# A change to a kernel

A Trainium2 kernel in Tile for eight cores. Each change is traced through the code before it is run; then its result is given, and at the end why.

## The inputs

From the reference program:

~~~python
kernel_name = 'mk_macaron_d1_jaxref_r4_af0282'
~~~

The reference program's inputs, by name, type and shape, before any split over the cores:

~~~text
L0_attn_X: bfloat16 [4, 512, 512]
L0_attn_ln_w: bfloat16 [512]
L0_attn_ln_b: bfloat16 [512]
L0_attn_W_in: bfloat16 [512, 1536]
L0_attn_W_out: bfloat16 [512, 512]
L0_ffn_gate_w: bfloat16 [512, 64]
L0_ffn_bias: bfloat16 [64]
L0_ffn_w_gate: bfloat16 [64, 512, 192]
L0_ffn_w_up: bfloat16 [64, 512, 192]
L0_ffn_w_down: bfloat16 [64, 192, 512]
L0_ffn_ws_gate: bfloat16 [512, 192]
L0_ffn_ws_up: bfloat16 [512, 192]
L0_ffn_ws_down: bfloat16 [192, 512]
~~~

## The kernel

This version passes the check below.

~~~python
import numpy as np
import concourse.bass as bass
from concourse import mybir
from concourse.kernels.custom_comms.operand import DstId, remote_transfer
from concourse.libnrt import (
    TRN2_NUM_CORES_PER_NODE,
    PhysicalAddress,
    get_dma_mask_from_physical,
    logical_to_physical_core_id,
)
A = mybir.AluOpType
AF = mybir.ActivationFunctionType
AX = mybir.AxisListType
BF = mybir.dt.bfloat16
F32 = mybir.dt.float32
F16 = mybir.dt.float16
I32 = mybir.dt.int32
U32 = mybir.dt.uint32
ALL = [list(range(8))]
M8 = ("core_a", "core_b", "hbm")
def input_shard_spec():
    return {
        "L0_attn_X": (("core_a", "core_b"), "hbm", None),
        "L0_ffn_w_gate": (M8, None, None),
        "L0_ffn_w_up": (M8, None, None),
        "L0_ffn_w_down": (M8, None, None),
    }
def _consts():
    p = np.arange(128)
    ident = np.eye(128)
    upper = (p[:, None] < p[None, :]).astype(np.float64)
    ones = np.ones((128, 128))
    i = np.arange(16)
    tok = (1 + 2 * p[:, None, None] + (256 * (i // 2) + i % 2)[None, :, None] + np.zeros((1, 1, 8))).reshape(128, 128)
    S = np.zeros((128, 8, 8, 12))
    for hi in range(12):
        for e in range(8):
            for lo in range(8):
                S[hi * 8 + e, lo, lo, hi] = 1
    S = S.reshape(128, 768)
    diag = np.zeros((128, 8))
    for hi in range(12):
        for e in range(8):
            diag[hi * 8 + e, e] = 1
    return np.concatenate([ident, upper, ones, tok, S, diag], 1).astype(np.float16)
def _rope():
    inv = 1.0 / 10000.0 ** (np.arange(0, 16, 2) / 16.0)
    ang = np.arange(512)[:, None] * inv[None, :]
    cos = np.repeat(np.cos(ang), 2, axis=1)
    sin = np.stack([-np.sin(ang), np.sin(ang)], axis=-1).reshape(512, 16)
    tab = np.concatenate([cos, sin], 1)
    return np.concatenate([tab, tab / np.sqrt(32.0)], 0).astype(np.float32)
def _partners():
    plans = []
    for slot in range(2):
        phys = [logical_to_physical_core_id(lg, slot, trn_type="TRN2") for lg in range(TRN2_NUM_CORES_PER_NODE)]
        plans.append({phys[lg]: phys[lg ^ 1] for lg in range(TRN2_NUM_CORES_PER_NODE)})
    assert plans[0] == plans[1]
    for a, b in plans[0].items():
        assert a // 8 == b // 8 and get_dma_mask_from_physical(a, b) == 0xFFFF
    return plans[0]
def _pair_swap(tc, dst, src, stream):
    partner = _partners()
    with tc.collective(replica_groups=ALL, shared_outs=[dst], sems=2, stream=stream) as cc:
        passed = cc.remote_sem_update_broadcast(cc.sems[1]).ins
        for arm in tc.SwitchCoreId([mybir.EngineType.Pool], n=TRN2_NUM_CORES_PER_NODE):
            pa = PhysicalAddress.from_phys(partner[arm.pa.phys])
            cc.remote_dma_fused([remote_transfer(dst_ids=[DstId(rid=pa.rid, pnc=pa.pnc)], dma_engine_mask=0xFFFF,
                                                 remote_sem=cc.sems[0].sem, src=src, dst=dst)])
        cc.wait_inc(cc.sems[0], 16, acquire=[dst])
        cc.wait_inc(cc.sems[1], passed.remote_sem_inc(), acquire=[dst])
def _to_first(tc, cc, sems, dst, src):
    for arm in tc.SwitchCoreId([mybir.EngineType.Pool], n=2 * TRN2_NUM_CORES_PER_NODE):
        r = arm.logical % 8
        chip = [logical_to_physical_core_id(arm.logical - r + k, arm.node_id_4, trn_type="TRN2") for k in range(8)]
        assert chip[r] == arm.pa.phys
        masks = [get_dma_mask_from_physical(p, chip[0]) for p in chip]
        for sem, d, x in zip(sems, dst, src):
            if r:
                pa = PhysicalAddress.from_phys(chip[0])
                cc.remote_dma_fused([remote_transfer(dst_ids=[DstId(rid=pa.rid, pnc=pa.pnc)], dma_engine_mask=masks[r],
                                                     remote_sem=sem.sem, src=x, dst=d[:, r])])
            else:
                cc.wait_inc(sem, sum(bin(m).count("1") for m in masks[1:]), acquire=[d])
def kernel(tc, ins, outs):
    nc = tc.nc
    X = ins["L0_attn_X"].rearrange("b s d -> (b s) d")
    out = outs[0].rearrange("b s d -> (b s) d")
    pid = nc.partition_id()
    cst_d = nc.inline_tensor(_consts(), name="cst_tab")
    identb_d = nc.inline_tensor(np.eye(128).astype(mybir.dt.np(BF)), name="identb_tab")
    rope_d = nc.inline_tensor(_rope(), name="rope_tab")
    with (
        tc.manual_schedule(engines={mybir.EngineType.SP, mybir.EngineType.Pool, mybir.EngineType.DVE}),
        tc.sbuf_pool(name="w", bufs=1) as wp,
        tc.sbuf_pool(name="act", bufs=1) as ap,
        tc.sbuf_pool(name="work", bufs=2) as wk,
        tc.tile_pool(name="dram", bufs=1, space=bass.MemoryType.DRAM) as dp,
    ):
        x0b = ap.tile([128, 2, 512], BF, name="x0b")
        xv = X.rearrange("(p t) d -> p t d", t=2)
        identb = wp.tile([128, 128], BF, name="identb")
        nc.sync.dma_start(out=x0b[:, 0], in_=xv[:, 0])
        nc.scalar.dma_start(out=x0b[:, 1], in_=xv[:, 1])
        nc.sync.dma_start(out=identb[:], in_=identb_d[:, :])
        cst = wp.tile([128, 4 * 128 + 768 + 8], F16, name="cst")
        nc.scalar.dma_start(out=cst[:], in_=cst_d[:, :])
        ident = cst[:, 0:128]
        upper = cst[:, 128:256]
        ones = cst[:, 256:384]
        tokc = cst[:, 384:512]
        Ssel = cst[0:96, 512:1280].rearrange("p (l s) -> p l s", l=8)
        diag = cst[0:96, 1280:1288]
        gw = wp.tile([128, 4, 64], BF, name="gw")
        nc.sync.dma_start(out=gw[:], in_=ins["L0_ffn_gate_w"].rearrange("(p c) e -> p c e", c=4))
        biasb = wp.tile([128, 64], BF, name="biasb")
        nc.sync.dma_start(out=biasb[:], in_=ins["L0_ffn_bias"][:].unsqueeze(0).broadcast_to([128, 64]))
        wsg = wp.tile([128, 4, 192], BF, name="wsg")
        wsu = wp.tile([128, 4, 192], BF, name="wsu")
        wsd = wp.tile([96, 2, 512], BF, name="wsd")
        nc.sync.dma_start(out=wsg[:], in_=ins["L0_ffn_ws_gate"].rearrange("(p c) f -> p c f", c=4))
        nc.sync.dma_start(out=wsu[:], in_=ins["L0_ffn_ws_up"].rearrange("(p c) f -> p c f", c=4))
        nc.sync.dma_start(out=wsd[:], in_=ins["L0_ffn_ws_down"].rearrange("(p c) d -> p c d", c=2))
        lnwb = wp.tile([128, 2, 4], BF, name="lnwb")
        nc.sync.dma_start(out=lnwb[:, 0], in_=ins["L0_attn_ln_w"].rearrange("(p c) -> p c", c=4))
        nc.sync.dma_start(out=lnwb[:, 1], in_=ins["L0_attn_ln_b"].rearrange("(p c) -> p c", c=4))
        wg = [wp.tile([128, 4, 192], BF, name=f"wg{e}") for e in range(8)]
        wu = [wp.tile([128, 4, 192], BF, name=f"wu{e}") for e in range(8)]
        wd = [wp.tile([128, 2, 512], BF, name=f"wd{e}") for e in range(8)]
        wgv = ins["L0_ffn_w_gate"].rearrange("e (p c) f -> e p c f", c=4)
        wuv = ins["L0_ffn_w_up"].rearrange("e (p c) f -> e p c f", c=4)
        wdv = ins["L0_ffn_w_down"].rearrange("e (p c) d -> e p c d", c=2)
        zt = wp.tile([128, 512], F16, name="zt")
        nc.gpsimd.memset(zt[:], 0.0)
        ybuf = {f: dp.tile([2240, 512], F16, name=f"y{f}") for f in "12"}
        paced = []
        def load(out, in_, pace=5, after=None):
            d = nc.sync.dma_start(out=out, in_=in_)
            if after is not None:
                tc.add_manual_dep(d.ins, after.ins.name, mybir.DependencyInfo(mybir.DependencyClass.Sync, mybir.DependencyReason.DATA), reason="hold back")
            if pace:
                if len(paced) >= pace:
                    tc.add_manual_dep(d.ins, paced[-pace], mybir.DependencyInfo(mybir.DependencyClass.Sync, mybir.DependencyReason.DATA), reason="pace")
                paced.append(d.ins.name)
        def load_expert(e, after=None):
            pace = 5 if e else 0
            load(wg[e][:], wgv[e], pace, after)
            load(wu[e][:], wuv[e], pace)
            load(wd[e][0:96], wdv[e], pace)
        def zero(f, h):
            y = ybuf[f]
            load(y[256 * h:256 * h + 256].rearrange("(p q) d -> p q d", q=2), zt[:].unsqueeze(1).broadcast_to([128, 2, 512]), 4)
            if h == 7:
                load(y[2048:2240].rearrange("(p q) d -> p q d", q=2), zt[0:96].unsqueeze(1).broadcast_to([96, 2, 512]), 4)
        load_expert(0)
        win = wp.tile([128, 4, 1536], BF, name="win")
        wout = wp.tile([128, 4, 512], BF, name="wout")
        ropeK = wp.tile([128, 2, 32], F32, name="ropeK")
        Qm = wp.tile([128, 4, 4, 256], F16, name="Qm")
        hz = [wp.tile([128, 2, 96], F16, name=f"hz{k}") for k in range(3)]
        ropeQ = wp.tile([128, 2, 32], F32, name="ropeQ")
        def load_win(k, after):
            load(win[:, :, k * 512:(k + 1) * 512], ins["L0_attn_W_in"].rearrange("(p c) f -> p c f", c=4)[:, :, k * 512:(k + 1) * 512], after=after)
        def load_attn(after):
            load(ropeK[:], rope_d[bass.ds((pid % 2) * 256, 256), :].rearrange("(p t) f -> p t f", t=2))
            load(ropeQ[:], rope_d[bass.ds((pid % 2) * 256 + 512, 256), :].rearrange("(p t) f -> p t f", t=2))
            load_win(0, after)
            load_win(2, None)
            wv = ins["L0_attn_W_out"].rearrange("(c p) d -> p c d", p=128)
            for h in range(2):
                load(wout[:, 2 * h:2 * h + 2], wv[:, 2 * h:2 * h + 2])
        iotaHi = wp.tile([128, 1, 12, 8], F16, name="iotaHi")
        iotaLo = wp.tile([128, 8, 128], F16, name="iotaLo")
        dumi = wp.tile([96, 8], F32, name="dumi")
        mhalf = wp.tile([128, 4], F32, name="mhalf")
        nc.vector.memset(mhalf[:], -0.5)
        bias = wp.tile([128, 1, 64], F32, name="bias")
        bmin = wp.tile([128, 1], F32, name="bmin")
        lnw = wp.tile([128, 2, 4], F32, name="lnw")
        fins = ap.tile([128, 2, 8, 512], BF, name="fins")
        wgu = [fins[:, 0, e].rearrange("p (c k) -> p c k", c=4) for e in range(8)]
        def reload(e):
            load(wd[e][:, 0], ins["L0_ffn_w_down"][e, 0:128])
            load(wd[e][:, 1], ins["L0_ffn_w_down"][e, 64:192])
            load(wgu[e][:, :, 64:128], wgv[e, :, :, 128:192])
            load(wgu[e][:, :, 0:64], wuv[e, :, :, 128:192])
        dum = wp.tile([1, 4], F32, name="dum")
        nc.vector.memset(dum[:], 0.0)
        def table(func, dep=None):
            nc.scalar.activation(dum[0:1, 1:2], dum[0:1, 0:1] if dep is None else dep, func, scale=0.0)
        table(AF.Silu)
        v3 = lambda a: a.rearrange("p (g e) -> p g e", e=8)
        class Front:
            def __init__(f, tag):
                f.tag = tag
                f.raw = tag == "1"
                if f.raw:
                    f.lgs = wk.tile([128, 2, 64], F32, name="lgs", tag="lgs")
                    f.csum = wk.tile([128, 64], F32, name="csum", tag="csum")
                f.xh = ap.tile([128, 2, 512], F16, name="xh" + tag, tag="xh")
                f.th = wk.tile([128, 2, 64], F32, name="th", tag="th")
                f.st = wk.tile([128, 2, 6], F32, name="st" + tag, tag="st")
                f.mv = ap.tile([128, 2, 2], F32, name="mv" + tag, tag="mv")
                f.ve = ap.tile([128, 2], F32, name="ve" + tag, tag="ve")
                f.rs = ap.tile([128, 2], F32, name="rs" + tag, tag="rs")
                f.xT = ap.tile([128, 4, 256], F16, name="xT" + tag, tag="xT")
                f.sb = wk.tile([128, 2, 64], F32, name="sb", tag="sb")
                f.g8 = wk.tile([128, 16, 8], F32, name="g8", tag="g8")
                f.gs = wk.tile([128, 2, 8], F32, name="gs", tag="gs")
                f.gm8 = wk.tile([128, 2, 8], F32, name="gm8", tag="gm8")
                f.tmp = wk.tile([128, 2, 64], F32, name="tmp", tag="tmp")
                f.t8 = wk.tile([128, 2, 8], F32, name="t8", tag="t8")
                f.mk = wk.tile([128, 8, 2, 8], F16, name="mk", tag="mk")
                f.mki = None
            def raw_logits(f):
                xr = ap.tile([128, 4, 256], BF, name="xr")
                with tc.psum_pool(name="psR", bufs=2) as ps:
                    for t in range(2):
                        pt = ps.tile([128, 4, 128], BF, name="ptr", tag="ptr")
                        for c in range(4):
                            nc.tensor.transpose(pt[:, c], x0b[:, t, c::4], identb[:])
                        nc.scalar.copy(xr[:, :, t * 128:(t + 1) * 128], pt[:])
                    lg = ps.tile([128, 2, 64], F32, name="lg", tag="lg", bufs=1)
                    cs = ps.tile([128, 64], F32, name="cs", tag="cs", bufs=1)
                    for c in range(4):
                        nc.tensor.matmul(cs[:], lhsT=ones, rhs=gw[:, c], start=(c == 0), stop=(c == 3))
                    nc.scalar.activation(f.csum[:], cs[:], AF.Copy, scale=-0.5)
                    for t in range(2):
                        for c in range(4):
                            nc.tensor.matmul(lg[:, t], lhsT=xr[:, c, t * 128:(t + 1) * 128], rhs=gw[:, c], start=(c == 0), stop=(c == 3))
                    nc.scalar.activation(f.lgs[:], lg[:], AF.Copy, scale=0.5)
            def stats(f, x, t):
                nc.vector.bn_stats(f.st[:, t], x)
                nc.vector.bn_aggr(f.mv[:, t], f.st[:, t])
                nc.vector.tensor_scalar(f.ve[:, t:t + 1], f.mv[:, t, 1:2], 1e-5, None, op0=A.add)
                nc.gpsimd.tensor_tensor(f.rs[:, t:t + 1], in0=f.ve[:, t:t + 1], in1=mhalf[:, 0:1], op=A.pow)
            def raw_tanh(f, t):
                nc.vector.scalar_tensor_tensor(f.lgs[:, t], in0=f.csum[:], scalar=f.mv[:, t, 0:1], in1=f.lgs[:, t], op0=A.mult, op1=A.add)
                nc.scalar.activation(f.th[:, t], f.lgs[:, t], AF.Tanh, scale=f.rs[:, t:t + 1])
            def rows(f, x, t):
                nc.vector.tensor_scalar(f.xh[:, t], x, f.mv[:, t, 0:1], f.rs[:, t:t + 1], op0=A.subtract, op1=A.mult)
            def xpose(f, ps, t, tag):
                pt = ps.tile([128, 4, 128], F16, name="pt", tag=tag)
                for c in range(4):
                    nc.tensor.transpose(pt[:, c], f.xh[:, t, c::4], ident)
                nc.scalar.copy(f.xT[:, :, t * 128:(t + 1) * 128], pt[:])
            def logits(f, lg, t):
                for c in range(4):
                    nc.tensor.matmul(lg, lhsT=f.xT[:, c, t * 128:(t + 1) * 128], rhs=gw[:, c], start=(c == 0), stop=(c == 3))
            def gate1(f, t):
                nc.vector.scalar_tensor_tensor(f.sb[:, t], in0=f.th[:, t], scalar=0.5, in1=bias[:, 0], op0=A.mult, op1=A.add)
                for g in range(8):
                    nc.vector.max(f.g8[:, 8 * t + g], f.sb[:, t, 8 * g:8 * g + 8])
            def gate2(f, ts):
                for t in ts:
                    nc.vector.tensor_tensor(f.gs[:, t], in0=f.g8[:, 8 * t:8 * t + 8, 0], in1=f.g8[:, 8 * t:8 * t + 8, 1], op=A.add)
                for t in ts:
                    nc.vector.max(f.gm8[:, t], f.gs[:, t])
                for t in ts:
                    nc.vector.scalar_tensor_tensor(v3(f.tmp[:, t]), in0=f.gs[:, t].unsqueeze(2).broadcast_to([128, 8, 8]), scalar=f.gm8[:, t, 3:4],
                                                   in1=v3(f.sb[:, t]), op0=A.is_ge, op1=A.mult)
                for t in ts:
                    nc.vector.max(f.t8[:, t], f.tmp[:, t])
                for t in ts:
                    f.mki = nc.vector.tensor_scalar(f.mk[:, :, t], v3(f.tmp[:, t]), f.t8[:, t, 5:6], None, op0=A.is_ge)
        def front1():
            f = Front("1")
            f.raw_logits()
            for t in range(2):
                f.stats(x0b[:, t], t)
            for t in range(2):
                f.raw_tanh(t)
            for t in range(2):
                f.rows(x0b[:, t], t)
            nc.vector.tensor_reduce(bmin[:], biasb[:], axis=AX.X, op=A.min)
            nc.vector.tensor_scalar(bias[:, 0], biasb[:], bmin[:, 0:1], 1.5, op0=A.subtract, op1=A.add)
            nc.vector.tensor_copy(lnw[:], lnwb[:])
            nc.gpsimd.iota(iotaHi[:], pattern=[[0, 1], [1, 12], [0, 8]], base=0, channel_multiplier=0, allow_small_or_imprecise_dtypes=True)
            nc.gpsimd.iota(iotaLo[:], pattern=[[1, 8], [0, 128]], base=0, channel_multiplier=0, allow_small_or_imprecise_dtypes=True)
            nc.gpsimd.iota(dumi[:], pattern=[[0, 4], [96, 2]], base=2049, channel_multiplier=1, allow_small_or_imprecise_dtypes=True)
            with tc.psum_pool(name="psA", bufs=2) as ps:
                for t in range(2):
                    f.xpose(ps, t, "pt")
            for t in range(2):
                f.gate1(t)
            f.gate2(range(2))
            return f
        def ffn(x, tag, f, hook=lambda ps, x, t: None):
            with tc.psum_pool(name="psG" + tag, bufs=1) as psG:
                return ffn_(x, tag, f, psG, hook)
        def ffn_(x, tag, f, psG, hook):
            raw = f.raw
            xh, xT, th, tmp, t8, mk, mki = f.xh, f.xT, f.th, f.tmp, f.t8, f.mk, f.mki
            xg = dp.tile([2048, 512], F16, name="xg" + tag)
            rcm = ap.tile([128, 8, 2, 8], F16, name="rcm" + tag, tag="rcm")
            rcw = ap.tile([128, 8, 2, 8], F16, name="rcw" + tag, tag="rcw")
            hs = ap.tile([96, 2, 256], F16, name="hs" + tag, tag="hs")
            if True:
                sg_ = wk.tile([128, 2, 64], F32, name="s", tag="s")
                wm = wk.tile([128, 2, 64], F32, name="wm", tag="wm")
                ws = wk.tile([128, 2], F32, name="wsum", tag="wsum")
                wr = wk.tile([128, 2], F32, name="wr", tag="wr")
                ww_ = wk.tile([128, 8, 2, 8], F16, name="wsnd", tag="wsnd")
                xgt = [xg[:].rearrange("(R p t) d -> t R p d", p=128, t=2)[t] for t in range(2)]
                with tc.collective(replica_groups=ALL, shared_outs=[*xgt, rcm[:], rcw[:]], sems=4, stream="xg") as cc:
                    got = []
                    def rows(t):
                        inc = cc.remote_dma_broadcast_einops(xgt[t], xh[:, t], remote_sem=cc.sems[t], repeat="R p f -> S R p f")
                        got.append((cc.sems[t], inc, xgt[t]))
                    def route(k, dst, src):
                        inc = cc.remote_dma_broadcast_einops(
                            dst[:].rearrange("p R t e -> p R (t e)"), src[:].rearrange("p S t e -> p S (t e)"),
                            remote_sem=cc.sems[k], rearrange="R p S f -> S p R f")
                        got.append((cc.sems[k], inc, dst[:]))
                    rows(0)
                    nc.gpsimd.tensor_scalar(sg_[:], th[:], 0.5, 0.5, op0=A.mult, op1=A.add)
                    for t in range(2):
                        nc.vector.scalar_tensor_tensor(wm[:, t], in0=tmp[:, t], scalar=t8[:, t, 5:6], in1=sg_[:, t], op0=A.is_ge, op1=A.mult, accum_out=ws[:, t:t + 1])
                    nc.vector.reciprocal(wr[:], ws[:])
                    for t in range(2):
                        nc.vector.tensor_scalar(ww_[:, :, t], v3(wm[:, t]), wr[:, t:t + 1], 1.25, op0=A.mult, op1=A.mult)
                    route(2, rcm, mk)
                    rows(1)
                    route(3, rcw, ww_)
                    for sem, inc, dst in got:
                        cc.wait_inc(sem, inc, acquire=[dst])
                if raw:
                    load_expert(1, mki)
                    for h in range(8):
                        zero("1", h)
                    for e in range(2, 8):
                        load_expert(e)
                sgs = wk.tile([96, 2, 256], F16, name="sgs", tag="sgs")
                psgs = []
                for c2 in range(2):
                    psg = psG.tile([96, 2, 256], F32, name="psg", tag=f"py{c2}")
                    for gi, w in enumerate((wsg, wsu)):
                        for c in range(4):
                            nc.tensor.matmul(psg[:, gi], lhsT=w[:, c, c2::2], rhs=xT[:, c], start=(c == 0), stop=(c == 3))
                    nc.scalar.activation(sgs[:, c2], psg[:, 0], AF.Silu)
                    psgs.append(psg)
            Mi = rcm[:].rearrange("p R t e -> p (R t) e")
            M0 = rcm[:, :, 0]
            idx = ap.tile([96, 8], I32, name="idx" + tag, tag="idx")
            sidx = ap.tile([96, 8], I32, name="sidx" + tag, tag="sidx")
            wsl = ap.tile([96, 8], F32, name="wsl" + tag, tag="wsl")
            y = ybuf[tag]
            yr = ap.tile([128, 2, 8, 512], F16, name="yr" + tag, tag="yr0")
            x1 = ap.tile([128, 2, 512], F32 if raw else BF, name="x1" + tag)
            with (tc.psum_pool(name="psE" + tag, bufs=2) as ps,
                  tc.manual_schedule(engines={mybir.EngineType.PE})):
                def junk(n, lhsT, rhs):
                    jt = ps.tile([128, 512], F32, name="junk", tag="po")
                    for _ in range(n):
                        nc.tensor.matmul(jt[0:lhsT.shape[1]], lhsT=lhsT, rhs=rhs, start=True, stop=True)
                Ms = wk.tile([128, 8, 1, 8], F16, name="Ms", tag="Ms")
                nc.vector.tensor_tensor(Ms[:, :, 0], in0=M0, in1=rcm[:, :, 1], op=A.add)
                pos = ps.tile([128, 8, 2, 8], F32, name="pos", tag="gu")
                nc.tensor.matmul(pos[:], lhsT=upper, rhs=Ms[:].broadcast_to([128, 8, 2, 8]), start=True, stop=False, skip_group_check=True)
                nc.tensor.matmul(pos[:, :, 1], lhsT=ident, rhs=M0, start=False, stop=False, skip_group_check=True)
                for j in range(7):
                    nc.tensor.matmul(pos[:, j + 1:8], lhsT=ones, rhs=Ms[:, j:j + 1].broadcast_to([128, 7 - j, 2, 8]),
                                     start=False, stop=(j == 6), skip_group_check=True)
                junk(5, ident, cst[:, 0:512])
                mt = wk.tile([128, 1, 128], F16, name="mt", tag="mt")
                nc.vector.tensor_tensor(mt[:, 0].rearrange("p (i e) -> p i e", e=8), in0=Mi, in1=tokc.rearrange("p (i e) -> p i e", e=8), op=A.mult)
                ww = rcw[:].rearrange("p R t e -> p (R t e)").unsqueeze(1)
                posf = pos[:].rearrange("p R t e -> p (R t e)")
                hi16 = wk.tile([128, 1, 128], mybir.dt.int16, name="hi16", tag="hi16")
                nc.vector.tensor_scalar(hi16[:, 0], posf, -3.5, 0.125, op0=A.add, op1=A.mult)
                lo16 = wk.tile([128, 1, 128], F16, name="lo16", tag="lo16")
                hv = hi16[:, 0].rearrange("p (i o e) -> p i o e", o=1, e=8)
                Am, Bm, Bv, Bw = ([wk.tile(sh, F16, name=f"{nm}{h}", tag=f"{nm}{h}", bufs=1) for h in range(2)]
                                  for nm, sh in (("Am", [128, 8, 12, 8]), ("Bm", [128, 8, 64]), ("Bv", [128, 8, 64]), ("Bw", [128, 8, 64])))
                nc.vector.scalar_tensor_tensor(lo16[:, 0], in0=hi16[:, 0], scalar=-8.0, in1=posf, op0=A.mult, op1=A.add)
                def cols(h):
                    return slice(64 * h, 64 * h + 64)
                for h in range(2):
                    if h == 0:
                        nc.vector.tensor_tensor(Am[h][:], in0=hv[:, 0:8].broadcast_to([128, 8, 12, 8]), in1=iotaHi[:].broadcast_to([128, 8, 12, 8]), op=A.is_equal)
                    nc.vector.tensor_tensor(Bm[h][:], in0=lo16[:, :, cols(h)].broadcast_to([128, 8, 64]), in1=iotaLo[:, :, cols(h)], op=A.is_equal)
                    nc.vector.tensor_tensor(Bv[h][:], in0=Bm[h][:], in1=mt[:, :, cols(h)].broadcast_to([128, 8, 64]), op=A.mult)
                nc.vector.tensor_tensor(Am[1][:], in0=hv[:, 8:16].broadcast_to([128, 8, 12, 8]), in1=iotaHi[:].broadcast_to([128, 8, 12, 8]), op=A.is_equal)
                for h in range(2):
                    nc.vector.tensor_tensor(Bw[h][:], in0=Bm[h][:], in1=ww[:, :, cols(h)].broadcast_to([128, 8, 64]), op=A.mult)
                for c2 in range(2):
                    nc.vector.scalar_tensor_tensor(hs[:, c2], in0=psgs[c2][:, 1], scalar=0.5, in1=sgs[:, c2], op0=A.mult, op1=A.mult)
                def slots1(B):
                    D = ps.tile([96, 8, 8], F32, name="D", tag="gu")
                    for i in range(16):
                        if i == 8 and B is Bv:
                            junk(2, ident, cst[:, 0:512])
                        nc.tensor.matmul(D[:], lhsT=Am[i // 8][:, i % 8].rearrange("p h e -> p (h e)"), rhs=B[i // 8][:, :, (i % 8) * 8:(i % 8) * 8 + 8], start=(i == 0), stop=(i == 15))
                    Dm = wk.tile([96, 8, 8], F16, name="Dm", tag="Dm")
                    nc.vector.tensor_tensor(Dm[:], in0=D[:], in1=diag.unsqueeze(1).broadcast_to([96, 8, 8]), op=A.mult)
                    return Dm
                def slots2(Dm):
                    ST = ps.tile([96, 8], F32, name="ST", tag="pte")
                    for l in range(8):
                        nc.tensor.matmul(ST[:], lhsT=Ssel[:, l], rhs=Dm[:, l, :], start=(l == 0), stop=(l == 7))
                    return ST
                Dv = slots1(Bv)
                Dw = slots1(Bw)
                ST = slots2(Dv)
                nc.vector.tensor_scalar(idx[:], ST[:], -1.0, 0.0, op0=A.add, op1=A.max)
                ST16 = wk.tile([96, 8], F16, name="ST16", tag="ST16")
                nc.vector.tensor_copy(ST16[:], ST[:])
                STw = slots2(Dw)
                nc.vector.tensor_copy(wsl[:], STw[:])
                dup = wk.tile([96, 7, 96], F16, name="dup", tag="dup", bufs=1)
                for e0, e1 in ((0, 4), (4, 7)):
                    R = ps.tile([96, e1 - e0, 96], F32, name="R", tag="po")
                    for e in range(e0, e1):
                        nc.tensor.matmul(R[:, e - e0], lhsT=ST16[:, e + 1:e + 2].broadcast_to([96, 96]), rhs=ident[0:96, 0:96], start=True, stop=True)
                    nc.vector.tensor_tensor(dup[:, e0:e1], in0=R[:], in1=ST16[:, e0:e1].unsqueeze(2).broadcast_to([96, e1 - e0, 96]), op=A.is_equal)
                nd = wk.tile([96, 8], F32, name="nd", tag="nd")
                nc.vector.memset(nd[:, 7:8], 0.0)
                nc.vector.tensor_reduce(nd[:, 0:7], dup[:], axis=AX.X, op=A.add)
                emp = wk.tile([96, 8], F32, name="emp", tag="emp")
                nc.vector.scalar_tensor_tensor(nd[:], in0=nd[:], scalar=0.0, in1=ST16[:], op0=A.is_equal, op1=A.mult)
                nc.vector.scalar_tensor_tensor(emp[:], in0=nd[:], scalar=0.0, in1=dumi[:], op0=A.is_equal, op1=A.mult)
                nc.vector.scalar_tensor_tensor(sidx[:], in0=nd[:], scalar=-1.0, in1=emp[:], op0=A.add, op1=A.add)
                ges = []
                for e in range(8):
                    ge = wk.tile([96, 512], F16, name="ge", tag="ge", bufs=8)
                    nc.gpsimd.indirect_dma_start(ge[:], None, xg[:], bass.IndirectOffsetOnAxis(ap=idx[:, e:e + 1].bitcast(U32), axis=0))
                    ges.append(ge)
                xes, hTs, oes, scat = {}, {}, {}, []
                def trans(e):
                    pt = ps.tile([128, 4, 96], F16, name="pte", tag="pte")
                    for c in range(4):
                        nc.tensor.transpose(pt[:, c], ges[e][:, c::4], ident[0:96, 0:96])
                    xes[e] = wk.tile([128, 4, 96], F16, name="xe", tag="xe", bufs=3)
                    nc.vector.tensor_copy(xes[e][:], pt[:])
                def up(e):
                    g, u = wg[e], wu[e]
                    if raw:
                        lhs = g[:, :, 0::2], g[:, :, 1::2], u[:, :, 0::2], u[:, :, 1::2]
                    else:
                        lhs = g[:, :, 0:128], wgu[e], u[:, :, 0:128]
                    m = lhs[0].shape[2]
                    gu = ps.tile([m, len(lhs), 96], F32, name="gu", tag="gu")
                    for k, l in enumerate(lhs):
                        for c in range(4):
                            nc.tensor.matmul(gu[:, k], lhsT=l[:, c], rhs=xes[e][:, c], start=(c == 0), stop=(c == 3))
                    sg = wk.tile([m, 2, 96], F16, name="sg", tag="sg", bufs=3)
                    h = hTs[e] = hz[e % 3][0:m]
                    nc.scalar.activation(sg[:], gu[:, 0:2], AF.Silu)
                    if raw:
                        nc.vector.tensor_tensor(h[:], in0=gu[:, 2:4], in1=sg[:], op=A.mult)
                    else:
                        nc.vector.tensor_tensor(h[:, 0], in0=gu[:, 2], in1=sg[:, 0], op=A.mult)
                        nc.vector.tensor_tensor(h[64:128, 1], in0=gu[0:64, 1], in1=sg[64:128, 1], op=A.mult)
                def back(e):
                    po = ps.tile([96, 512], F32, name="po", tag="po")
                    m = 96 if raw else 128
                    for c2 in range(2):
                        nc.tensor.matmul(po[:], lhsT=hTs[e][:, c2], rhs=wd[e][0:m, c2], start=(c2 == 0), stop=(c2 == 1))
                    oe = wk.tile([96, 512], F16, name="oe", tag="oe", bufs=4)
                    if e == 0:
                        nc.scalar.activation(oe[:], po[:], AF.Copy, scale=wsl[:, e:e + 1])
                    else:
                        ow = wk.tile([96, 512], F16, name="ow", tag="ow")
                        nc.scalar.activation(ow[:], po[:], AF.Copy, scale=wsl[:, e:e + 1])
                        pm = ps.tile([96, 512], F32, name="pm", tag="po")
                        nc.tensor.matmul(pm[:], lhsT=dup[:, e - 1], rhs=oes[e - 1][:], start=True, stop=True)
                        nc.vector.tensor_tensor(oe[:], in0=pm[:], in1=ow[:], op=A.add)
                    oes[e] = oe
                    d = nc.gpsimd.indirect_dma_start(y[:], bass.IndirectOffsetOnAxis(ap=sidx[:, e:e + 1].bitcast(U32), axis=0), oe[:], None, compute_op=A.add)
                    if e >= 1:
                        tc.declare_no_dep(d.ins, scat[-1], reason="neighbouring experts write distinct rows")
                    if e >= 2:
                        tc.add_manual_dep(d.ins, scat[-2], mybir.DependencyInfo(mybir.DependencyClass.Sync, mybir.DependencyReason.DATA), reason="same rows")
                    scat.append(d.ins.name)
                    if raw and e == 3:
                        load_win(1, d)
                    if raw and e == 7:
                        load_attn(d)
                pieces = [(t, c0, 256) for t in range(2) for c0 in (0, 256)]
                pys = []
                def shared(pool, tag):
                    t, c0, n = pieces[len(pys)]
                    py = pool.tile([128, n], F32, name="py", tag=tag)
                    for c2 in range(2):
                        nc.tensor.matmul(py[:], lhsT=hs[:, c2, t * 128:(t + 1) * 128], rhs=wsd[:, c2, c0:c0 + n], start=(c2 == 0), stop=False)
                    pys.append(py)
                shared(psG, "py0")
                shared(psG, "py1")
                junk(7, ident, cst[:, 0:512])
                trans(0)
                trans(1)
                up(0)
                for e in range(8):
                    if e + 2 < 8:
                        trans(e + 2)
                    if e + 1 < 8:
                        up(e + 1)
                    back(e)
                if raw:
                    m = nc.vector.memset(Qm[:], 0.0)
                    tc.add_manual_dep(m.ins, scat[-1], mybir.DependencyInfo(mybir.DependencyClass.Sync, mybir.DependencyReason.DATA), reason="hold back")
                    nc.vector.memset(fins[:, 1], 0.0)
                    for h in hz:
                        nc.vector.memset(h[0:64, 1], 0.0)
                junk(20 if raw else 12, oes[7][:, 0:128], oes[7][:])
                shared(ps, "gu")
                shared(ps, "gu")
                def total():
                    for (t, c0, n), py in zip(pieces, pys):
                        c = slice(c0, c0 + n)
                        for R in range(8):
                            nc.tensor.matmul(py[:], lhsT=ident, rhs=yr[:, t, R, c], start=False, stop=(R == 7))
                        nc.vector.tensor_tensor(x1[:, t, c], in0=py[:], in1=x[:, t, c], op=A.add)
                        if c0 + n == 512:
                            hook(ps, x1, t)
                last = [(0, 0, 512), (1, 0, 256), (1, 256, 512)]
                fin = [] if raw else [fins[:, t, :, a:b] for t, a, b in last]
                with tc.collective(replica_groups=ALL, shared_outs=[yr[:], *fin], sems=4 + len(fin), stream="y") as cc:
                    sends = []
                    for k, (t, c0, n) in enumerate(pieces):
                        src = y[0:2048].rearrange("(S p t) d -> t p S d", p=128, t=2)[t][:, :, c0:c0 + n]
                        dst = yr[:, t, :, c0:c0 + n]
                        inc = cc.remote_dma_broadcast_einops(dst, src, remote_sem=cc.sems[k], rearrange="R p S f -> S p R f")
                        sends.append((cc.sems[k], inc, dst))
                    for sem, inc, dst in sends:
                        cc.wait_inc(sem, inc, acquire=[dst])
                    if not raw:
                        total()
                        _to_first(tc, cc, cc.sems[4:], fin, [x1[:, t, a:b] for t, a, b in last])
                if raw:
                    total()
            return x1, yr[:, 1, 7]
        class Norm:
            def __init__(n):
                n.st = ap.tile([128, 2, 6], F32, name="sta")
                n.mv = ap.tile([128, 2, 2], F32, name="mva")
                n.vv = ap.tile([128, 2, 2], F32, name="vva")
                n.r2 = ap.tile([128, 2, 2], F32, name="r2a")
                n.z2 = ap.tile([128, 2, 512], F16, name="z2")
                n.xaT = ap.tile([128, 2, 4, 128], F16, name="xaT")
            def hook(n, ps, x, t):
                if t == 1:
                    n.trans(ps, "gu", 0, ())
                n.norm(x, t)
            def trans(n, ps, tag, t, dve):
                pt = ps.tile([128, 4, 128], F16, name="pt", tag=tag)
                for c in range(4):
                    nc.tensor.transpose(pt[:, c], n.z2[:, t, c::4], ident)
                for c in range(4):
                    if c in dve:
                        nc.vector.tensor_scalar(n.xaT[:, t, c], pt[:, c], lnw[:, 0, c:c + 1], lnw[:, 1, c:c + 1], op0=A.mult, op1=A.add)
                    else:
                        nc.scalar.activation(n.xaT[:, t, c], pt[:, c], AF.Identity, scale=lnw[:, 0, c:c + 1], bias=lnw[:, 1, c:c + 1])
            def norm(n, x, t):
                if t == 0:
                    table(AF.Exp, x[0:1, 0, 0:1])
                nc.vector.bn_stats(n.st[:, t], x[:, t])
                nc.vector.bn_aggr(n.mv[:, t], n.st[:, t])
                nc.vector.tensor_scalar(n.vv[:, t, 0:1], n.mv[:, t, 1:2], 1.0 + 1e-5, 1e-10, op0=A.mult, op1=A.add)
                nc.vector.tensor_scalar(n.vv[:, t, 1:2], n.mv[:, t, 1:2], 1e-5, None, op0=A.add)
                nc.gpsimd.tensor_tensor(n.r2[:, t], in0=n.vv[:, t], in1=mhalf[:, 0:2], op=A.pow)
                nc.vector.tensor_scalar(n.z2[:, t], x[:, t], n.mv[:, t, 0:1], n.r2[:, t, 0:1], op0=A.subtract, op1=A.mult)
        def attn(x, n):
            return attn_(x, n, ap)
        def attn_(x, n, tp):
            mv, r2, z2 = n.mv, n.r2, n.z2
            xz = tp.tile([128, 512], F32, name="xz")
            xzp = tp.tile([128, 2, 2, 512], BF, name="xzp")
            xaT = n.xaT
            KT = tp.tile([128, 2, 4, 256], F16, name="KT")
            V = tp.tile([128, 2, 2, 16, 33], F16, name="V")
            nc.gpsimd.memset(V[:, 0, :, :, 32:33], 1.0)
            ctx = tp.tile([128, 2, 16, 32], F16, name="ctx")
            nmx = tp.tile([128, 32], F32, name="nmx")
            x2 = ap.tile([128, 2, 512], F32, name="x2")
            units = [(ch, qt, j) for qt in range(2) for ch in range(4) for j in range(4)]
            with tc.psum_pool(name="psF", bufs=2) as ps, tc.manual_schedule(engines={mybir.EngineType.PE}):
                ab = tp.tile([128, 2, 2], F32, name="ab")
                for t in range(2):
                    nc.gpsimd.tensor_scalar(ab[:, t, 0:1], r2[:, t, 1:2], 1.0, None, op0=A.add)
                    nc.gpsimd.tensor_scalar(ab[:, t, 1:2], r2[:, t, 1:2], mv[:, t, 0:1], -1.0, op0=A.mult, op1=A.mult)
                    nc.gpsimd.tensor_scalar(xz[:], x[:, t], ab[:, t, 0:1], ab[:, t, 1:2], op0=A.mult, op1=A.add)
                    nc.gpsimd.tensor_copy(xzp[:, t, 0], xz[:])
                    nc.gpsimd.tensor_tensor(xzp[:, t, 1], in0=xz[:], in1=xzp[:, t, 0], op=A.subtract)
                def big(name):
                    return ps.tile([128, 512], F32, name=name, tag="big", bufs=3)
                def proj(lh, k, name):
                    pq = big(name)
                    for c in range(4):
                        nc.tensor.matmul(pq[:], lhsT=lh[:, c], rhs=win[:, c, k * 512:(k + 1) * 512], start=(c == 0), stop=(c == 3))
                    return pq
                def rope1(src, tab, scale=1.0):
                    q16 = wk.tile([128, 16, 32], F16, name="q16", tag="q16", bufs=3)
                    sv = src[:].rearrange("p (h d) -> p h d", d=32)
                    ta = wk.tile([128, 16, 16], F32, name="ta", tag="ta")
                    tb = wk.tile([128, 16, 16], F32, name="tb", tag="tb")
                    nc.vector.tensor_tensor(ta[:], in0=sv[:, :, 0:16], in1=tab[:, 0:16].unsqueeze(1).broadcast_to([128, 16, 16]), op=A.mult)
                    for k in range(2):
                        nc.vector.tensor_tensor(tb[:, :, k::2], in0=sv[:, :, 1 - k:16:2], in1=tab[:, 16 + k:32:2].unsqueeze(1).broadcast_to([128, 16, 8]), op=A.mult)
                    nc.scalar.activation(q16[:, :, 16:32], sv[:, :, 16:32], AF.Copy, scale=scale)
                    nc.vector.tensor_tensor(q16[:, :, 0:16], in0=ta[:], in1=tb[:], op=A.add)
                    return q16
                def rope2(q16, t, isq):
                    pt = ps.tile([128, 4, 128], F16, name="ptq", tag="st")
                    for c in range(4):
                        nc.tensor.transpose(pt[:, c], q16[:, 4 * c:4 * c + 4].rearrange("p h d -> p (h d)"), ident)
                    if isq:
                        for j in range(4):
                            r = slice(32 * j, 32 * j + 32)
                            if t:
                                nc.scalar.copy(Qm[r, :, j, t * 128:(t + 1) * 128], pt[r])
                            else:
                                nc.vector.tensor_copy(Qm[r, :, j, t * 128:(t + 1) * 128], pt[r])
                    else:
                        nc.scalar.copy(KT[:, 0, :, t * 128:(t + 1) * 128], pt[:])
                def val(t):
                    pv = proj(xaT[:, t], 2, "pv")
                    nc.scalar.copy(V[:, 0, t, :, 0:32], pv[:].rearrange("p (h d) -> p h d", d=32))
                Ps, PTs, dgs, pvs = {}, {}, {}, {}
                def stage_s(u):
                    ch, qt, j = units[u]
                    sm = big("sm")
                    nc.tensor.matmul(sm[:], lhsT=Qm[:, ch, j, qt * 128:(qt + 1) * 128], rhs=KT[:, :, ch], start=True, stop=True)
                    nc.vector.reduce_max(nmx[:, u:u + 1], sm[:], axis=AX.X, negate=True)
                    if u % 2 or u >= 28:
                        Ps[u] = wk.tile([128, 4, 128], F16, name="P", tag="P", bufs=3)
                        nc.scalar.activation(Ps[u][:].rearrange("p a b -> p (a b)"), sm[:], AF.Exp, bias=nmx[:, u:u + 1])
                    else:
                        dgs[u] = wk.tile([128, 1, 128], F16, name="dg", tag="dg", bufs=4)
                        nc.gpsimd.tensor_scalar(dgs[u][:, 0], ident, nmx[:, u:u + 1], None, op0=A.mult)
                def stage_t(u, dve=False):
                    ch, qt, j = units[u]
                    PTs[u] = wk.tile([128, 4, 128], F16, name="PT", tag="PT", bufs=5)
                    if u % 2 or u >= 28:
                        pt = ps.tile([128, 4, 128], F16, name="pT", tag="st")
                        for kt in range(4):
                            nc.tensor.transpose(pt[:, kt], Ps[u][:, kt], ident)
                        if dve:
                            nc.vector.tensor_copy(PTs[u][:], pt[:])
                        else:
                            nc.scalar.copy(PTs[u][:], pt[:])
                        return
                    sT = ps.tile([128, 4, 128], F32, name="sT", tag="st")
                    for kt in range(4):
                        nc.tensor.matmul(sT[:, kt], lhsT=KT[:, kt // 2, ch, (kt % 2) * 128:(kt % 2) * 128 + 128], rhs=Qm[:, ch, j, qt * 128:(qt + 1) * 128],
                                         start=(kt == 0), stop=False, skip_group_check=True)
                    nc.tensor.matmul(sT[:], lhsT=ones, rhs=dgs[u][:].broadcast_to([128, 4, 128]), start=False, stop=True, skip_group_check=True)
                    nc.scalar.activation(PTs[u][:], sT[:], AF.Exp)
                def stage_v(u):
                    ch, qt, j = units[u]
                    if j == 0:
                        pvs[0] = ps.tile([128, 4, 33], F32, name="pvo", tag="pvo", bufs=2)
                    pv = pvs[0]
                    for kt in range(4):
                        nc.tensor.matmul(pv[:, j], lhsT=PTs[u][:, kt], rhs=V[:, kt // 2, kt % 2, 4 * ch + j], start=(kt == 0), stop=(kt == 3))
                    if j == 3:
                        rc = wk.tile([128, 4], F32, name="rc", tag="rc")
                        nc.vector.reciprocal(rc[:], pv[:, :, 32])
                        nc.vector.tensor_tensor(ctx[:, qt, 4 * ch:4 * ch + 4], in0=pv[:, :, 0:32], in1=rc[:].unsqueeze(2).broadcast_to([128, 4, 32]), op=A.mult)
                poos = {}
                def outproj(t, c):
                    if c == 0:
                        poos[t] = ps.tile([128, 512], F32, name="poo", tag="poo", bufs=1)
                        for k in range(2):
                            nc.tensor.matmul(poos[t][:], lhsT=identb[:], rhs=xzp[:, t, k], start=(k == 0), stop=False)
                    pt = ps.tile([128, 128], F16, name="ptc", tag="st")
                    nc.tensor.transpose(pt[:], ctx[:, t, 4 * c:4 * c + 4].rearrange("p h d -> p (h d)"), ident)
                    cT = wk.tile([128, 128], F16, name="cT", tag="cT")
                    nc.vector.tensor_copy(cT[:], pt[:])
                    return cT
                def outproj_b(t, c, cT):
                    nc.tensor.matmul(poos[t][:], lhsT=cT[:], rhs=wout[:, c], start=False, stop=(c == 3))
                def qk(t, k):
                    q = k == 0
                    return rope1(proj(xaT[:, t], k, "pq"), (ropeQ if q else ropeK)[:, t], float(1.0 / np.sqrt(32.0)) if q else 1.0)
                fl = lambda a: a.rearrange("p c k -> p (c k)")
                fv = lambda a: a.rearrange("p t h d -> p (t h d)")
                k0 = qk(0, 1)
                pq = proj(xaT[:, 0], 0, "pq")
                n.trans(ps, "st", 1, (0, 1, 2, 3))
                q0 = rope1(pq, ropeQ[:, 0], float(1.0 / np.sqrt(32.0)))
                k1 = qk(1, 1)
                rope2(k0, 0, False)
                val(0)
                q1 = qk(1, 0)
                rope2(k1, 1, False)
                _pair_swap(tc, fl(KT[:, 1]), fl(KT[:, 0]), "pk")
                rope2(q0, 0, True)
                val(1)
                _pair_swap(tc, fv(V[:, 1]), fv(V[:, 0]), "pv")
                rope2(q1, 1, True)
                f = Front("2")
                def fill(n):
                    jt = big("junk")
                    for _ in range(n):
                        nc.tensor.matmul(jt[:], lhsT=ident, rhs=KT[:, :, 0], start=True, stop=True)
                cT = {}
                starts = {10: (0, 0), 14: (0, 1), 18: (0, 2), 22: (0, 3), 28: (1, 0), 30: (1, 1)}
                for i in range(32):
                    stage_s(i)
                    if i == 4:
                        nc.vector.tensor_scalar(zt[0:1, 0:1], V[0:1, 1, 1, 15, 0:1], 0.0, None, op0=A.mult)
                        for h in range(8):
                            zero("2", h)
                        for e in range(8):
                            reload(e)
                    if i >= 3:
                            stage_t(i - 3, i >= 30)
                    if i >= 5:
                        stage_v(i - 5)
                    if i in starts:
                        cT[i] = outproj(*starts[i])
                    if i - 1 in starts:
                        outproj_b(*starts[i - 1], cT[i - 1])
                    if i == 24:
                        f.stats(poos[0][:], 0)
                        nc.scalar.copy(x2[:, 0], poos[0][:])
                    if i == 26:
                        f.rows(poos[0][:], 0)
                    if i == 29:
                        f.xpose(ps, 0, "st")
                stage_v(27)
                stage_t(29, True)
                stage_t(30, True)
                stage_v(28)
                stage_t(31, True)
                table(AF.Silu, Ps[31][0:1, 0, 0:1])
                stage_v(29)
                c2 = outproj(1, 2)
                stage_v(30)
                stage_v(31)
                outproj_b(1, 2, c2)
                lg = big("lg")
                f.logits(lg[:, 0:64], 0)
                tc.keep_in_program_order(nc.scalar.activation(f.th[:, 0], lg[:, 0:64], AF.Tanh, scale=0.5))
                fill(1)
                c3 = outproj(1, 3)
                fill(1)
                outproj_b(1, 3, c3)
                f.stats(poos[1][:], 1)
                nc.scalar.copy(x2[:, 1], poos[1][:])
                f.gate1(0)
                f.rows(poos[1][:], 1)
                fill(8)
                f.xpose(ps, 1, "st")
                f.gate2([0])
                fill(2)
                lg = big("lg")
                f.logits(lg[:, 0:64], 1)
                nc.scalar.activation(f.th[:, 1], lg[:, 0:64], AF.Tanh, scale=0.5)
                f.gate1(1)
                f.gate2([1])
            return x2, f
        n = Norm()
        x1, yrlast = ffn(x0b, "1", front1(), n.hook)
        x2, front2 = attn(x1, n)
        x3, _ = ffn(x2, "2", front2)
        if True:
            ov = out.rearrange("(R p t) d -> p R t d", p=128, t=2)
            with tc.If(pid == 0):
                for k, (t, a, b) in enumerate([(0, 0, 512), (1, 0, 256), (1, 256, 512)]):
                    eng = nc.sync if k % 2 else nc.scalar
                    eng.dma_start(out=ov[:, 0, t, a:b], in_=x3[:, t, a:b])
                    eng.dma_start(out=ov[:, 1:8, t, a:b], in_=fins[:, t, 1:8, a:b])
~~~

## The check

Each version is built for the chip and then run in the instruction-level simulator with its race detector on. The run must end, and the outputs must be finite and agree with the reference within bounds. A version can fail by a data race, a semaphore race, a deadlock, NaN or inf, wrong values, a read of memory that it has not written, or a refusal by the build. The simulator fills memory that was never written with NaN and refuses most reads of bytes that still belong to an earlier tile. Tile gives a tile its slot at its first write; tiles of one tag take their slots in the order in which the code first writes them, while other ready work may be reordered; a deadlock over slots is found when the kernel is built.

## Change 1, to the kernel above

~~~diff
--- before.py
+++ after.py
@@ -69,7 +69,7 @@
                                                  remote_sem=cc.sems[0].sem, src=src, dst=dst)])
         cc.wait_inc(cc.sems[0], 16, acquire=[dst])
         cc.wait_inc(cc.sems[1], passed.remote_sem_inc(), acquire=[dst])
-def _to_first(tc, cc, sems, dst, src):
+def _to_first(tc, cc, done, sems, dst, src):
     for arm in tc.SwitchCoreId([mybir.EngineType.Pool], n=2 * TRN2_NUM_CORES_PER_NODE):
         r = arm.logical % 8
         chip = [logical_to_physical_core_id(arm.logical - r + k, arm.node_id_4, trn_type="TRN2") for k in range(8)]
@@ -79,7 +79,7 @@
             if r:
                 pa = PhysicalAddress.from_phys(chip[0])
                 cc.remote_dma_fused([remote_transfer(dst_ids=[DstId(rid=pa.rid, pnc=pa.pnc)], dma_engine_mask=masks[r],
-                                                     remote_sem=sem.sem, src=x, dst=d[:, r])])
+                                                     remote_sem=sem.sem, src=x, dst=d[:, r])], local_sem=done)
             else:
                 cc.wait_inc(sem, sum(bin(m).count("1") for m in masks[1:]), acquire=[d])
 def kernel(tc, ins, outs):
@@ -515,7 +515,7 @@
                             hook(ps, x1, t)
                 last = [(0, 0, 512), (1, 0, 256), (1, 256, 512)]
                 fin = [] if raw else [fins[:, t, :, a:b] for t, a, b in last]
-                with tc.collective(replica_groups=ALL, shared_outs=[yr[:], *fin], sems=4 + len(fin), stream="y") as cc:
+                with tc.collective(replica_groups=ALL, shared_outs=[yr[:], *fin], sems=5 + len(fin), stream="y") as cc:
                     sends = []
                     for k, (t, c0, n) in enumerate(pieces):
                         src = y[0:2048].rearrange("(S p t) d -> t p S d", p=128, t=2)[t][:, :, c0:c0 + n]
@@ -526,7 +526,7 @@
                         cc.wait_inc(sem, inc, acquire=[dst])
                     if not raw:
                         total()
-                        _to_first(tc, cc, cc.sems[4:], fin, [x1[:, t, a:b] for t, a, b in last])
+                        _to_first(tc, cc, cc.sems[4], cc.sems[5:], fin, [x1[:, t, a:b] for t, a, b in last])
                 if raw:
                     total()
             return x1, yr[:, 1, 7]
~~~

### Trace

1. The hunks in order.
   - `_to_first` gains a parameter `done`.
   - Each `remote_dma_fused` in the `if r:` arm gains `local_sem=done`.
   - The "y" collective asks for `5 + len(fin)` semaphores instead of `4 + len(fin)`.
   - The call passes `cc.sems[4]` as `done` and `cc.sems[5:]` as the receive semaphores.
   - No tile, tag, PSUM bank, shape or data index changes.

2. Semaphore counts, raw call (tag "1"): `fin` is empty, so 5 semaphores are taken. The loop `for k, ... in enumerate(pieces)` uses 0, 1, 2 and 3. `sems[4]` is neither incremented nor waited on there, and `_to_first` is not called. No printed line waits on this idle semaphore.

3. Semaphore counts, second call (tag "2"): `fin` has three views, so 8 semaphores are taken. Pieces use 0 to 3, `done` is 4, and `cc.sems[5:]` is 5, 6 and 7. `zip(sems, dst, src)` therefore still makes three trips: 5 with `(0,0,512)`, 6 with `(1,0,256)`, 7 with `(1,256,512)`. Is any transfer dropped or shifted by the slice? No: three semaphores meet three destinations and three sources.

4. Receive waits on core 0: `cc.wait_inc(sem, sum(bin(m).count("1") for m in masks[1:]), ...)` runs for 5, 6 and 7. The senders still use `remote_sem=sem.sem` on the same index, and the masks are unchanged. Does `done` feed any of these? It is index 4, separate from both the pieces and the receives, so no wait can be met by a foreign increment. The counts close as before.

5. Is the semaphore budget at risk? One more is requested per "y" collective. A NeuronCore has 256 hardware semaphores according to the Trainium skill's overview, of which some are reserved. The rest of the allocation is left out, and one more is small growth.

6. Operand form: `remote_sem=sem.sem` is a raw handle inside `remote_transfer`, while `local_sem=done` passes the collective's own object to a method of `cc`. `cc.remote_dma_broadcast_einops(..., remote_sem=cc.sems[k])` also gives a `cc` method that object. The signature of `remote_dma_fused` is not printed, so a refusal cannot be shown.

7. Who increments and who waits on `done`? On a core with r = 1, three trips each issue a transfer that raises `sems[4]` locally when its sending is complete; r = 4 and r = 7 do the same. On core 0 the arm takes `else` and never touches it. The only waits inside this collective are `cc.wait_inc(sem, inc, acquire=[dst])` over `sends` (0 to 3) and the `else` arm's waits on 5 to 7. No line waits on `done`, on any core.

8. Does that matter? After the third issue, a sending core leaves the `with tc.collective` block. The DMA page of the Trainium skill puts a DMA's semaphore increment after its data has landed, so issuing the transfer does not order that increment. The three sets of increments are therefore still in flight when the core closes the collective and goes on to the end, where `tc.If(pid == 0)` gives it nothing to do. Any release or clear of `sems[4]` on that core has no wait tying it to those increments.

9. Can core 0's waits stand in? They order core 0 behind arrivals signalled by `remote_sem` on 5 to 7. That is a different semaphore on a different core. No message returns to the sender afterwards, so this does not order the sender's local increment. Before the change the sends named no local semaphore, and each remote increment in the arm had its wait on core 0.

10. Data side: the source `x1[:, t, a:b]` is written by `total()` before the sends and has no later writer. `fins[:, 1]` was zeroed earlier and later reloaded as weights; its last readers and the remote writes keep their places. No new byte is read or written, so values and NaN stay as they were, and with no later writer of `x1` the sends' reads of it add no memory race.

11. Deadlock: the change adds no wait line, and every existing wait keeps its count. Nothing can newly stall on the printed lines.

12. Weighing: the one finding is `local_sem=done` raised three times on seven cores and never waited on. It would be met at the end of the "y" collective of the second call, as an increment unordered with the semaphore's clear. How the collective handles its semaphores on exit is not printed, so a pass remains possible if nothing there touches an unwaited semaphore. The forecast is a semaphore race.

Verdict before the run: it fails with a semaphore race (chance of passing: 36 in 100).

### Result

The version failed with a semaphore race.

~~~text
concourse.bass_interp.WorkerRaceCondition: Worker process crashed during simulation: 2 (exit code 1), 3 (exit code 1), 4 (exit code 1), 5 (exit code 1), 6 (exit code 1)
Worker 2 raised bass_rust.SemaphoreRace: Pool (I-6329) clears semaphore 106:collective_5_88 from 80 to 0 but is not ordered after these increments of it, which may then land after it:
Pool (I-2717) (incremented it to 48)
Pool (I-2718) (incremented it to 64)
Pool (I-2719) (incremented it to 80)
(The other workers' errors are in this exception's `raised`, and on stderr.)
~~~

## Trying a fix

Step 8 found this. Worker 2's Pool clear I-6329 is unordered with I-2717, I-2718 and I-2719, which raise semaphore 106 to 48, 64 and 80: 16 from each of three sends with `local_sem=done`. One announced count of 48 on sending arms must cover them.

~~~diff
--- before.py
+++ after.py
@@ -83,4 +83,6 @@
             else:
                 cc.wait_inc(sem, sum(bin(m).count("1") for m in masks[1:]), acquire=[d])
+        if r:
+            cc.wait_inc(done, 16 * len(src), acquire_for_writing=src)
 def kernel(tc, ins, outs):
     nc = tc.nc
~~~

The announced 48 must be reached before the kernel ends, so the clear becomes ordered after all three increments. Waiting once for the full sum leaves no uncounted increment beside a partial wait. Core 0 sends nothing, and the join pads its slot. No later line writes `x1`. The main risk is that worker 2's 16 per send is a mask-dependent count and other cores gain fewer, which would deadlock them. Chance of passing: 80 in 100.

The patched version deadlocked.

~~~text
concourse.bass_interp.DeadlockException: Deadlock detected!
 Core 4 deadlocked waiting for Sem97 (barrier_Pool_Activation_PE_DVE_SP_release), sem=0 is_ge 1 in instruction I-6574
 Core 4 deadlocked waiting for Sem97 (barrier_Pool_Activation_PE_DVE_SP_release), sem=0 is_ge 1 in instruction I-6576
~~~

### A second try, on top of the first

The semaphore race is no longer reported, but the first patch likely fell short in its count. Core 4 now has instructions I-6574 and I-6576 waiting for Sem97, the release of a barrier over five engines, so likely one of its engines is held before that barrier. The one wait the patch added is for `16 * len(src)`, that is 48, on every sending core. The 16 was read from worker 2 alone. Each transfer runs under `dma_engine_mask=masks[r]`, and the receive side already counts one increment per set bit of a mask. If the local semaphore gains the same number, a core whose mask has fewer bits never reaches 48. The repair counts the bits of `masks[r]` for each of the three sends; on worker 2 this likely remains 48.

~~~diff
--- before.py
+++ after.py
@@ -84,5 +84,5 @@
                 cc.wait_inc(sem, sum(bin(m).count("1") for m in masks[1:]), acquire=[d])
         if r:
-            cc.wait_inc(done, 16 * len(src), acquire_for_writing=src)
+            cc.wait_inc(done, len(src) * bin(masks[r]).count("1"), acquire_for_writing=src)
 def kernel(tc, ins, outs):
     nc = tc.nc
~~~

Each sending arm then announces what its own three transfers raise, and the join pads shorter arms to the largest total. The end of the kernel waits for it, so the clear stays ordered and no core waits for increments that never come. The risk is that local increments do not follow the mask and that core 4 hangs for another reason; the values of the masks are not printed. Chance of passing: 83 in 100.

The patched version passed the check.

The passing run bears out the mask's bit count and the order before the clear; the patched version was not run on a chip. The patch cures the fault and keeps `local_sem=done`, giving up nothing printed. The first try's "One announced count of 48 on sending arms must cover them" is false: 48 is right only for a mask with 16 set bits. The two patches differ in nothing but this number, so at least one sending core's mask does not have 16 set bits; that it is core 4's is a guess at unprinted values. The 48, 64 and 80 in the message are values of the semaphore, which held 32 before these three sends; the sends themselves add 80 - 32 = 48 on worker 2.

## Why change 1 failed

In the tool's settled behaviour, each announced count is waited for at the end of a Tile kernel. Before the change these sends named no local semaphore, so they put no increment on a `cc.sems` semaphore of the sender that had to be announced. The change adds the three increments and announces none of them, so nothing orders the clear of the semaphore after them.

The runs add a second rule: the announced count must be the one that the core's own transfers raise, likely one increment per set bit of `masks[r]` and per send. The first patch's fixed 16 per send deadlocked, and the count taken from the mask passed.

No printed data depends on this count.

The trace in hindsight. The forecast was right, and steps 7 and 8 decided it: "No line waits on `done`, on any core" holds against the code.

Step 10 is false where it says "`fins[:, 1]` was zeroed earlier and later reloaded as weights": `wgu` is built from `fins[:, 0, e]`, so `reload` writes `fins[:, 0]`, while `fins[:, 1]` is only zeroed before the remote writes.

Step 12 placed the clear "at the end of the "y" collective"; the message does not give its place, so that stays a guess. Step 6 rested on an unprinted signature; the run reached simulation, which settles that doubt. Step 8's conditional about a clear is settled too: there is one. Its "therefore still in flight" says more than is shown: the clear found all three increments counted, and what the message reports is only the missing order.

To carry over. When a change adds a local completion semaphore to remote sends that take a `dma_engine_mask` inside a collective, look for a wait announced on the sending core with the full count, taken from that core's own engine mask; a receiver's wait on a different semaphore does not order the sender's increments before the clear.
